# A change to a kernel

A Trainium2 kernel in raw Bass. Each change is traced through the code before it is run; then its result is given, and at the end why.

## The inputs

From the reference program:

~~~python
kernel_name = 'mk_gps_d1_gnn_r32_4b149e'
~~~

The reference program's inputs, by name, type and shape:

~~~text
x: float32 [3125, 256]
src: int32 [53125]
dst: int32 [53125]
edge_type_400: int32 [53125]
L0_gnn_rel1: float32 [400, 256]
L0_gnn_W_in1: float32 [256, 256]
L0_gnn_W_out1: float32 [256, 256]
L0_gnn_W_loop1: float32 [256, 256]
L0_gnn_b1: float32 [256]
L0_gnn_rel2: float32 [400, 256]
L0_gnn_W_in2: float32 [256, 256]
L0_gnn_W_out2: float32 [256, 256]
L0_gnn_W_loop2: float32 [256, 256]
L0_gnn_b2: float32 [256]
L0_gnn_res: float32 [1]
L0_gnn_mu_w: float32 [256, 256]
L0_gnn_mu_b: float32 [256]
L0_mix_Wq: float32 [4, 256, 256]
L0_mix_Wk: float32 [4, 256, 256]
L0_mix_Wv: float32 [4, 256, 256]
L0_mix_Wo: float32 [4, 256, 256]
L0_mix_bo: float32 [4, 256]
L0_mix_ln1_g: float32 [4, 256]
L0_mix_ln1_b: float32 [4, 256]
L0_mix_W1: float32 [4, 256, 1024]
L0_mix_b1: float32 [4, 1024]
L0_mix_W2: float32 [4, 1024, 256]
L0_mix_b2: float32 [4, 256]
L0_mix_ln2_g: float32 [4, 256]
L0_mix_ln2_b: float32 [4, 256]
L0_ffn_sW1: float32 [256, 256]
L0_ffn_sb1: float32 [256]
L0_ffn_sW2: float32 [256, 128]
L0_ffn_sb2: float32 [128]
L0_ffn_sW3: float32 [128, 256]
L0_ffn_sb3: float32 [256]
L0_ffn_eW1: float32 [4, 256, 128]
L0_ffn_eb1: float32 [4, 128]
L0_ffn_eW2: float32 [4, 128, 64]
L0_ffn_eb2: float32 [4, 64]
L0_ffn_eW3: float32 [4, 64, 256]
L0_ffn_eb3: float32 [4, 256]
L0_ffn_gW: float32 [256, 4]
L0_ffn_gb: float32 [4]
~~~

## The kernel

This version passes the check below. Parts that the changes do not touch are left out, as marked.

~~~python
from contextlib import ExitStack
import numpy as np
import concourse.bass as bass
from concourse import mybir
F32 = mybir.dt.float32
I32 = mybir.dt.int32
ALU = mybir.AluOpType
ACT = mybir.ActivationFunctionType
AX = mybir.AxisListType.X
ds = bass.ds
P = 128
D = 256
KC = D // P
T = 125
EP = P
GT = 5
HEADS, DH = 8, 32
# ... lines 18 to 21 left out
RING = 8
SLOTS = 4
# ... lines 24 to 32 stand in the diff
    E = io["src"].shape[0]
    L, _, FF = io["L0_mix_W1"].shape
    FC = FF // P
    NT = N // T
    NG = NT // GT
# ... lines 38 to 43 left out
    at_joint, at_group, steps = {}, {}, sum(STEPS_FRONT)
    for lay in range(L):
        at_joint[lay] = steps
# ... lines 47 to 53 left out
    RU, UW, BU = RING // UNIT, WIN // UNIT, BLOCK // UNIT
# ... lines 55 to 63 left out
    SCALE = float(DH) ** -0.25
# ... lines 65 to 69 left out
    KM = 8
# ... lines 71 to 77 left out
    with ExitStack() as ctx:
        def sb(name, shape, dt=F32):
            return ctx.enter_context(nc.sbuf_tensor(name, shape, dt))
        def sem(name):
            return ctx.enter_context(nc.semaphore(name))
        def bank(name):
            return ctx.enter_context(nc.psum_tensor(name, [P, 512], F32))
        ps_seg = [bank("ps_seg0"), bank("ps_seg1")]
        ps_hid = [bank("ps_hid0"), bank("ps_hid1")]
        ps_dn, ps_kv, ps_x1, ps_x2 = bank("ps_down"), bank("ps_kv"), bank("ps_x1"), bank("ps_x2")
        def halves(b):
            return [b[:, 0:D], b[:, D:2 * D]]
        ps_down, ps_b, (ps_turn_a, ps_q) = halves(ps_dn), halves(ps_x1), halves(ps_x2)
        ps_qT = [(ps_x2, 0), (ps_x2, 1), (ps_x1, 0), (ps_x1, 1), (ps_x2, 0)]
        ps_two, ps_turn = [ps_dn, ps_kv], [ps_x1, ps_x2]
        xres = sb("xres", [T, NT, D])
        qT_all = sb("qT_all", [P, NT, KC * T])
        accp = sb("acc", [P, 2 * NT, AW])
        acc = accp[0:T]
        wqkv = sb("wqkv", [P, KC, 3 * D])
        wo = sb("wo", [P, KC, D])
        wff = sb("wff", [P, 2 * KC * FF])
        w1 = wff[:, 0:KC * FF].rearrange("p (c f) -> p c f", c=KC)
        w2 = wff[:, KC * FF:].rearrange("p (f d) -> p f d", f=FC)
        ln1p = sb("ln1p", [P, 2, KC])
# ... lines 103 to 119 left out
        ones = sb("ones", [P, P])
        head_mask = sb("head_mask", [P, P])
        zeros = sb("zeros", [T, AW])
        xh = sb("xh", [T, GT, D])
        hT = sb("hT", [P, GT, KC, T])
        gT = sb("gT", [P, 2, FC, T])
        xha = sb("xha", [T, 2, D])
        hTa = sb("hTa", [P, 2, KC, T])
        kv5p = sb("kv5", [P, GT, 2 * KC, P + 1])
# ... lines 129 to 136 stand in the diff
        ctxacc = sb("ctxacc", [P, KC, P + 1])
        ctxm, ctxT = kdiag, sb("ctxT", [P, KC, P])
# ... lines 139 to 142 left out
        mv = sb("mv", [T, GT, 2])
        var = sb("var", [T, GT])
        seed = sb("seed", [T, GT], I32)
# ... lines 146 to 151 stand in the diff
        flat_s = qT_all[:, :, :].rearrange("p t n -> p (t n)")
        flat_r = rg[:, :, :].rearrange("p r d -> p (r d)")
# ... lines 154 to 190 left out
        part = sb("part", [T, 1])
# ... lines 192 to 251 left out
        s_xha = sem("front_xh_ready")
        s_tra = counted("front_xh_transposed", 2)
        s_hTa = counted("front_hT_ready", 1)
        s_kv = sem("kv_done")
        s_kve = counted("kv_copied", 1)
        s_q = counted("q_done", 2)
        s_qe = counted("q_copied", 1)
        s_km = sem("kmax_dve")
        s_kmT = sem("kmax_transposed")
        s_kdg = sem("kmax_diagonal")
        s_kmB = sem("kmax_spread")
        s_ks = sem("k_shifted")
        s_ke = sem("k_exp")
        s_kf = sem("context_fade_ready")
        s_ctx = counted("context_done", 1)
        s_cacc = counted("context_added", 1)
        s_qd = sem("q_dve")
        s_qs = sem("q_shifted")
        s_qx = sem("q_exp")
        s_qn = sem("q_normed")
        s_qtr = counted("q_transposed", 1)
        s_qTe = counted("qT_copied", 1)
# ... lines 274 to 278 left out
        s_ao = counted("attention_done", 1)
# ... lines 280 to 285 left out
        s_gel = counted("gelu_done", 2)
        s_fo = counted("ffn_done", 1)
        s_xf = counted("x_ffn_added", 1)
# ... lines 289 to 324 left out
        class Chain:
            def __init__(self, eng, s, base=0):
                self.eng, self.s, self.base, self.n = eng, s, base, 0
# ... lines 328 to 335 left out
        def inv_sqrt(dve, chain, variance, v, bits, y, t, between=lambda: None):
# ... lines 337 to 350 left out
        def norm_stats(dve, chain, rows, between=lambda: None):
# ... lines 352 to 374 left out
        def transpose_rows(pe, dst, rows):
            for c in range(KC):
                ins = pe.transpose(dst[:, c * T:(c + 1) * T], rows[:, c * P:(c + 1) * P], ident[0:T, 0:T])
            return ins
        def pair(j):
            return j // 2 * 2, min(j // 2 * 2 + 2, GT)
# ... lines 381 to 394 left out
        def is_last(gi):
            return gi == NG - 1
        def is_first(gi):
            return gi == 0
        def marks(lay, gi):
            n = STEPS_GROUP[lay][gi] // UNIT
            if lay < L - 1:
                at = dict(up0=2, up1=4, down0=5, up2=7, down1=8, up3=10, down2=11, up4=13, down3=14, ctx=15, end=16)
# ... lines 403 to 412 stand in the diff
        for name, cols in (("mu", KC * D), ("sW1", KC * D), ("sW2", KC * P), ("sW3", D), ("eW1", NX * KC * P),
                           ("eW2", NX * EH2), ("eW3", NX * D), ("gW", KC * NX)):
            offs[name] = (at, at + cols)
            at += cols
        assert at <= 2 * KC * FF
# ... lines 418 to 452 left out
        def load_w1(eng, lay):
            eng.dma_start(w1, rows_of(io["L0_mix_W1"][lay])).then_inc(s_w1, 16)
            eng.dma_start(b1p[:, :], columns(io["L0_mix_b1"][lay]),
                         allow_slow_non_contiguous=True).then_inc(s_w1, 16)
        def load_w2(eng, lay):
            eng.dma_start(w2, rows_of(io["L0_mix_W2"][lay])).then_inc(s_w2, 16)
# ... lines 459 to 463 left out
        def _(sp):
# ... lines 465 to 498 left out
            for m in range(GL):
                sp.dma_start(rel_d[:, m * D:(m + 1) * D], io[f"L0_gnn_rel{m + 1}"]).then_inc(s_rel, 16)
            load_qkv(sp, 0)
            sp.dma_start(res_b[:, :], io["L0_gnn_res"].partition_broadcast(T)).then_inc(s_par, 16)
            load_wo(sp, 0)
            load_ln2(sp, 0)
            load_b2(sp, 0)
# ... lines 506 to 513 stand in the diff
                        sp.wait_ge(s_edge[u], it * (2 * 16 * UNIT) + 2 * 16 * UNIT)
                    sp.dma_start(rel2_d[ds(it * (RING // BLOCK) + h, 1)].rearrange("o p (s d) -> p (o s) d", d=D),
                                 rg[:, h * BLOCK:(h + 1) * BLOCK, D:]).then_inc(s_r2st[h], 16)
            sp.wait_ge(s_tr, DENSE_LAYER * NT + (DENSE_GROUP + 2) * GT)
            dense_rows(0)
            for st in s_r2st:
                sp.wait_ge(st, 16 * (STEPS2 // RING) + 16)
            for k in range(SLOTS):
                sp.wait_ge(s_h1[k], 16 * (len(range(k, NT, SLOTS)) + 1))
# ... lines 523 to 534 left out
        def _(pool):
# ... lines 536 to 543 left out
            for ch, (at, _end) in enumerate(CHUNKS):
                pool.iota(enum_i[:, ch, :], [[1, EP]], base=at, channel_multiplier=EP)
            pool.iota(iota_i, [[1, T]], base=0, channel_multiplier=0).then_inc(s_ppool, 1)
            pool.wait_ge(s_ppool, 1)
            pool.affine_select(out=ident[:, :], in_=ident[:, :], compare_op=ALU.not_equal, fill=1.0, base=0,
                               pattern=[[-1, P]], channel_multiplier=1)
# ... lines 550 to 556 stand in the diff
            pool.wait_ge(s_tab, 1)
            for g in range(GL):
# ... lines 559 to 634 left out
        def _(dve):
# ... lines 636 to 734 left out
            def edge_units(base, per, first=False):
# ... lines 736 to 751 left out
                def unit():
                    k = done[0]
                    done[0] += 1
                    before = k // UW - 1 if not (first and k < UW) else None
# ... lines 756 to 766 left out
                    else:
                        dve.wait_ge(s_edge[k % RU], (n + 1 + STEPS2 // RING) * (16 * UNIT))
                        at = t0 + k * UNIT
# ... lines 770 to 774 left out
                def upto(k):
                    while done[0] < k:
                        unit()
                def one(most):
                    if done[0] < most:
                        unit()
                def flush():
                    assert done[0] * UNIT == per
                    row_numbers(per // WIN - 1)
                    add(per // WIN - 1)
                return upto, one, flush
# ... lines 786 to 791 stand in the diff
                    self.la = la
                    self.km = Chain(dve, s_km, self.grp * KM + (la + 1))
                    self.qd = Chain(dve, s_qd, self.grp * 3)
                def row(self, j):
                    return x_row(self.ga * GT + j)
                def stats(self, between):
                    hold(dve, s_xr, self.grp + 1)
                    stats_of("a", self.la, self.ga, self.row, between)
                def norm(self, j):
                    dve.wait_ge(s_tra, self.tn + (j + 1 if j else 2))
                    dve.tensor_scalar(xha[:, j % 2, :], self.row(j), mv[:, j, 0:1], rstd[:, j:j + 1], ALU.subtract, ALU.mult)\
                        .then_inc(s_xha, 1)
# ... lines 804 to 815 stand in the diff
                    dve.tensor_tensor(kdiag[:, :, :], ident[:, :].unsqueeze(1).broadcast_to([P, KC, P]),
                                      ktop[:, :].unsqueeze(2).broadcast_to([P, KC, P]), ALU.mult).then_inc(s_kdg, 1)
                    km(dve.tensor_tensor(kdrop[:, :], krun[:, :], ktop[:, :], ALU.subtract))
                    km.wait()
# ... lines 820 to 834 stand in the diff
                def q_max(self):
                    dve.wait_ge(s_qe, self.tn + (GT + 1))
                    self.qd(dve.tensor_reduce(qm[:, :], self.qh, AX, ALU.max))
                def q_shift(self):
                    self.qd.wait()
                    dve.tensor_tensor(self.qh, self.qh, self.qmb, ALU.subtract).then_inc(s_qs, 1)
                def q_sum(self):
                    dve.wait_ge(s_qx, self.grp + 1)
                    self.qd(dve.tensor_reduce(qm[:, :], self.qh, AX, ALU.add))
                    self.qd.wait()
                    self.qd(dve.reciprocal(qm[:, :], qm[:, :]))
                def q_scale(self):
                    self.qd.wait()
                    dve.tensor_tensor(self.qh, self.qh, self.qmb, ALU.mult).then_inc(s_qn, 1)
            class Feed:
                def __init__(self, lay, gi):
                    self.lay, self.gi, self.grp = lay, gi, gi + lay * NG
                    self.tn = (gi + lay * NG) * GT
                def row(self, j):
                    return x_row(self.gi * GT + j)
# ... lines 855 to 857 left out
                def stats(self, between, beside=lambda j: None):
                    def rows(j):
                        beside(j)
                        hold(dve, s_xa, self.tn + (j + 2))
                        return self.row(j)
                    stats_of("b", self.lay, self.gi, rows, between)
                def norm(self, j):
                    dve.wait_ge(s_tr, self.tn + (j + 1))
                    dve.tensor_scalar(xh[:, j, :], self.row(j), mv[:, j, 0:1], rstd[:, j:j + 1], ALU.subtract, ALU.mult)\
                        .then_inc(s_xh, 1)
# ... lines 868 to 872 left out
                def add_ffn(self, j):
                    if j == 0:
                        dve.wait_ge(s_b2, self.grp + 1)
                    dve.wait_ge(s_fo, self.tn + ((j if j < 3 else GT - 1) + 2))
                    dve.tensor_tensor(self.row(j), self.row(j), ps_down[j % 2][0:T, :], ALU.add).then_inc(s_xf, 1)
# ... lines 878 to 910 stand in the diff
                rs(dve.reciprocal(rsum[:, :], ctxacc[:, :, P]))
                rs.wait()
                for c in range(KC):
                    ins = dve.scalar_tensor_tensor(ctxm[:, c, :], ctxacc[:, c, 0:P], rsum[:, c:c + 1],
                                                   head_mask[:, :], ALU.mult, ALU.mult)
# ... lines 916 to 927 stand in the diff
                b.add_attention(0)
# ... lines 929 to 942 stand in the diff
                n = Feed(lay, gi + 1) if not is_last(gi) else None
                m = marks(lay, gi)
                upto(m["up0"])
                if f:
                    f.stats(lambda: one(m["up1"]))
# ... lines 948 to 1034 left out
            def dense(g):
# ... lines 1036 to 1050 left out
                def scale(t, j):
# ... lines 1052 to 1056 left out
                def update(t, j):
                    dve.wait_ge(s_dt, t + (g * NT + 1))
                    v = result(t, j)
                    dve.scalar_tensor_tensor(v, v, res_b[:, 0:1], staged[j % SLOTS][2], ALU.mult, ALU.add).then_inc(s_hn, 1)
                def dense_tile(t, j, first, last):
# ... lines 1062 to 1068 left out
                    dve.tensor_tensor(result(t, j), ps_two[j % 2][0:T, 0:D], gb_b[:, :], ALU.add).then_inc(s_db, 1)
                    if not first:
                        update(t - 1, j - 1)
                scale(0, 0)
                scale(1, 1)
                dense_tiles(dve, dense_tile)
                update(NT - 1, NT - 1)
                hold(dve, s_hn, (g + 1) * NT)
# ... lines 1077 to 1097 stand in the diff
            general(1)
            dense(1)
# ... lines 1100 to 1103 left out
            def stage_h2(gi):
                dve.wait_ge(s_etr, gi * GT + GT)
                dve.tensor_copy(qrow[:, :, :], acc[:, ds(gi * GT, GT), 0:D]).then_inc(s_erow, 1)
            def group_z(gi, last):
                ed = Chain(dve, s_ed, gi * NORM_STEPS + 1)
                def stats(j):
                    hold(dve, s_emz, gi * GT + (j + 2))
                    ed(dve.bn_stats(stat[:, j, :], z_row(gi * GT + j)))
# ... lines 1112 to 1144 left out
            def spread(v):
# ... lines 1146 to 1197 left out
        def _(act):
            start(act, s_hTa, s_kve, s_qe, s_qTe, s_hT, s_gel, s_dT, s_eT, s_exT, s_e1a, s_e2a)
            def copy(dst, src):
                return act.activation(dst, src, ACT.Identity)
            act.wait_ge(s_ln, LN0)
            for t in range(NT):
                ins = act.activation(xres[:, t, :], xres[:, t, :], ACT.Identity, bias=shift_all[:, t:t + 1],
                                     scale=rstd_all[:, t:t + 1])
# ... lines 1206 to 1211 stand in the diff
                def norm_out(self, j):
                    act.wait_ge(s_tra, self.tn + (j + 3))
                    act.wait_ge(s_q, self.tn + (j + 1 if j else 2))
                    for c in range(KC):
                        ins = act.activation(hTa[:, j % 2, c, :], ps_turn_a[:, c * T:(c + 1) * T], ACT.Identity,
                                             bias=ln1p[:, 1, c:c + 1], scale=ln1p[:, 0, c:c + 1])
                    ins.then_inc(s_hTa, 1)
                def kv_out(self, j):
                    if j == 0:
                        act.wait_ge(s_ctx, self.grp + 1)
                    act.wait_ge(s_kv, self.tn + (j + 1))
                    copy(kv5[:, j, :, 0:P], ps_kv[0:T, :].rearrange("p (c d) -> p c d", d=P)).then_inc(s_kve, 1)
                def q_out(self, j):
                    if j == 0:
                        act.wait_ge(s_qtr, self.tn + 1)
                    act.wait_ge(s_q, self.tn + (j + 3))
                    if j < GT - 1:
                        act.wait_ge(s_tra, self.tn + (j + 4))
                    copy(qrow[:, j, :], ps_q[0:T, :]).then_inc(s_qe, 1)
                def k_exp(self):
                    act.wait_ge(s_km, self.grp * KM + (self.la + 8))
# ... lines 1233 to 1242 stand in the diff
                    for j in range(0, GT, 2):
                        z = pair(j)[1]
                        act.wait_ge(s_qtr, self.tn + (z + 1))
                        copy(qT_all[:, self.ga * GT + j:self.ga * GT + z, :],
                             ps_qT[j][0][:, 0:(z - j) * D].rearrange("p (j n) -> p j n", n=D)[:, :, 0:KC * T])\
                            .then_inc(s_qTe, z - j)
            class Feed:
                def __init__(self, lay, gi):
                    self.tn = (gi + lay * NG) * GT
                def norm_out(self, j):
                    z = pair(j)[1]
                    act.wait_ge(s_tr, self.tn + (GT + z))
                    turned = ps_x1[:, 0:(z - j) * D].rearrange("p (j n) -> p j n", n=D)
                    for c in range(KC):
                        ins = act.activation(hT[:, j:z, c, :], turned[:, :, c * T:(c + 1) * T], ACT.Identity,
                                             bias=ln2p[:, 1, c:c + 1], scale=ln2p[:, 0, c:c + 1])
                    ins.then_inc(s_hT, z - j)
                def gelu(self, j):
                    act.wait_ge(s_fo, self.tn + (j if j else 1))
                    for hf in range(2):
                        act.wait_ge(s_up, self.tn * 2 + (2 * j + hf + 1))
                        for f in range(FC // 2):
                            ff = hf * (FC // 2) + f
# ... lines 1266 to 1285 stand in the diff
                else:
                    load_graph(act, GL - 1)
# ... lines 1288 to 1344 left out
            def dense(g):
                def dense_tanh(t, j):
                    act.wait_ge(s_db, t + (g * NT + 3))
                    row = h_new[j % SLOTS] if g == 0 else at_tile(acc, t)[:, 0:D]
                    act.activation(row, row, ACT.Tanh).then_inc(s_dt, 1)
                def dense_tile(t, j, first, last):
# ... lines 1351 to 1353 left out
                    copy(gT[:, j % 2, 4:6, :].rearrange("p f t -> p (f t)"), ps_hid[1][:, 0:2 * T]).then_inc(s_dT, 1)
                    if not first:
                        dense_tanh(t - 1, j - 1)
                dense_tiles(act, dense_tile)
# ... lines 1358 to 1365 stand in the diff
                    act.wait_ge(s_wqkv, (lay + 2) * (5 * 16))
                for gi in range(NG):
                    if dense_before(lay, gi):
                        act.wait_ge(s_ctx, (lay + 1) * NG + gi)
# ... lines 1370 to 1408 left out
        def _(pe):
# ... lines 1410 to 1427 left out
            def edge_units(base, per):
                u0, w0 = base // UNIT, base // WIN
                done = [0]
                def upto(k):
                    while done[0] < k:
# ... lines 1433 to 1438 left out
                        for s in range(u * UNIT, (u + 1) * UNIT):
                            ins = pe.matmul(ps_seg[(base // WIN + w) % 2][0:T, 0:AW], hot[:, s % RING, :], xg[:, s % RING, :],
                                            start=s % WIN == 0, stop=s % WIN == WIN - 1)
# ... lines 1442 to 1447 stand in the diff
                def turn(self, j):
                    if j == 0:
                        pe.wait_ge(s_qTe, self.tn + 1)
                    pe.wait_ge(s_hTa, self.tn + (j + 1))
                    pe.wait_ge(s_xha, self.tn + (j + 1))
                    transpose_rows(pe, ps_turn_a, xha[:, j % 2, :]).then_inc(s_tra, 1)
                def qkv(self, j):
                    pe.wait_ge(s_hTa, self.tn + (j + 2))
                    if j == 0:
                        pe.wait_ge(s_cacc, self.grp + 1)
# ... lines 1458 to 1460 left out
                    ins.then_inc(s_kv, 1)
                    pe.wait_ge(s_qe, self.tn + (j + 1))
                    for c in range(KC):
                        ins = pe.matmul(ps_q[0:T, :], hTa[:, j % 2, c, :], wqkv[:, c, 0:D], start=c == 0, stop=c == KC - 1)
                    ins.then_inc(s_q, 1)
                def k_top(self):
                    pe.wait_ge(s_km, self.grp * KM + (self.la + 5))
                    pe.wait_ge(s_kve, self.tn + (GT + 1))
                    transpose_rows(pe, ps_kv, kmax[:, :]).then_inc(s_kmT, 1)
# ... lines 1470 to 1483 stand in the diff
                    if j == 0:
                        pe.wait_ge(s_qn, self.grp + 1)
                    if j == GT - 1:
                        pe.wait_ge(s_qTe, self.tn + 3)
                    b, half = ps_qT[j]
                    transpose_rows(pe, halves(b)[half], qrow[:, j, :]).then_inc(s_qtr, 1)
            class Feed:
                def __init__(self, lay, gi):
                    self.lay, self.gi = lay, gi
                    self.tn = (gi + lay * NG) * GT
# ... lines 1494 to 1504 left out
                def turn(self, j):
                    pe.wait_ge(s_hT, self.tn + (pair(j)[0] + 1))
                    pe.wait_ge(s_xh, self.tn + (j + 1))
                    transpose_rows(pe, ps_b[j % 2], xh[:, j, :]).then_inc(s_tr, 1)
# ... lines 1509 to 1519 left out
                def down(self, j):
                    pe.wait_ge(s_xf, self.tn + (min(j, 3) + 1))
                    pe.wait_ge(s_gel, self.tn * 2 + (2 * j + 4))
                    for f in range(FC):
# ... lines 1524 to 1561 stand in the diff
                    ins = pe.matmul(ps_kv[:, c * D:(c + 1) * D], ctxT[:, c, :], wo[:, c, :], start=True, stop=c > 0)
# ... lines 1563 to 1580 stand in the diff
                f = Front(lay + 1, gi - 1) if lay < L - 1 and not is_first(gi) else None
                b = Feed(lay, gi)
                n = Feed(lay, gi + 1) if not is_last(gi) else None
# ... lines 1584 to 1654 left out
            def dense(g):
# ... lines 1656 to 1679 left out
                turn_sums(0, 0)
                dense_tiles(pe, dense_tile)
# ... lines 1682 to 1694 stand in the diff
                    if dense_before(lay, gi):
                        general(0)
                        dense(0)
                    iteration(lay, gi, edge_units(at_group[lay, gi], STEPS_GROUP[lay][gi]))
# ... lines 1699 to 1775 left out
def kernel(**inputs):
# ... lines 1777 to 1780 left out
    for name, value in inputs.items():
        a = np.ascontiguousarray(value)
        arrays[name] = a
        io[name] = nc.dram_tensor(name, a.shape, mybir.dt.from_np(a.dtype), kind="ExternalInput").ap()
# ... lines 1785 to 1787 left out
~~~

## The check

Each version is built for the chip and then run in the instruction-level simulator with its race detector on. The run must end, and the outputs must be finite and agree with the reference within bounds. A version can fail by a data race, a semaphore race, a deadlock, NaN or inf, wrong values, a read of memory that it has not written, or a refusal by the build. The simulator fills memory that was never written with NaN and refuses most reads of bytes that still belong to an earlier tile.

## Change 1, to the kernel above

~~~diff
--- before.py
+++ after.py
@@ -24,9 +24,9 @@
 UNIT = 2
 WIN = 8
 BLOCK = 4
-STEPS_FRONT = (16, 16, 16, 8, 8)
-STEPS_JOINT = (0, 32, 32, 40)
-STEPS_GROUP = ((24, 24, 24, 24, 24), (24, 24, 24, 24, 24), (24, 24, 32, 32, 32), (56, 56, 56, 56, 56))
+STEPS_FRONT = (16, 16, 16, 16, 16)
+STEPS_JOINT = (16, 24, 24, 40)
+STEPS_GROUP = ((24, 16, 24, 24, 24), (24, 16, 24, 24, 24), (24, 24, 32, 32, 32), (56, 56, 56, 56, 56))
 DENSE_LAYER, DENSE_GROUP = 2, 2
 def build(nc, io, out):
     N = io["x"].shape[0]
@@ -129,8 +129,10 @@
         kv5 = kv5p[0:T]
         wg = [t.rearrange("p (m c n) -> p m c n", m=3, c=KC) for t in
               (kv5p[:, :, :, :].rearrange("p j c n -> p (j c n)")[:, 0:3 * KC * D], wqkv[:, :, :].rearrange("p c n -> p (c n)"))]
-        k5, v5 = kv5[:, :, 0:KC, 0:P], kv5[:, :, KC:, :]
         qrow = sb("qrow", [T, GT, D])
+        kv5s = [kv5, wff[0:T, 0:GT * 2 * KC * (P + 1)].rearrange("p (j c n) -> p j c n", j=GT, c=2 * KC)]
+        k5s, v5s = [b[:, :, 0:KC, 0:P] for b in kv5s], [b[:, :, KC:, :] for b in kv5s]
+        k5 = k5s[0]
         kmax = sb("kmax", [T, D])
         ktop, krun, kdrop, kfade = (sb(n, [P, KC]) for n in ("ktop", "krun", "kdrop", "kfade"))
         kdiag = sb("kdiag", [P, KC, P])
@@ -146,6 +148,7 @@
         rstd = sb("rstd", [T, GT])
         tmp = sb("tmp", [T, GT])
         norm = qm[:, 0:NT]
+        qrows = [qrow, xh]
         staged = [(xg[0:T, k, 0:D], rg2[0:T, k, :], xh[:, k, :]) for k in range(SLOTS)]
         h_new = [rg2[0:T, SLOTS + k, :] for k in range(SLOTS)]
         flat_g = gT[:, :, :, :].rearrange("p s f t -> p (s f t)")
@@ -403,10 +406,17 @@
             else:
                 at = dict(up0=4, up1=8, down0=9, up2=13, down1=14, up3=18, down2=19, up4=23, down3=24, ctx=24, end=24)
             return {m: -(-n * k // at["end"]) for m, k in at.items()}
+        def front_marks(ga):
+            return [-(-STEPS_FRONT[ga] // UNIT * k // GT) for k in range(1, GT + 1)]
         def joint_marks(la):
             n = STEPS_JOINT[la] // UNIT
-            front = n // 2
-            return [front] + [front + (n - front) * k // 4 for k in (1, 2, 3)] + [n]
+            parts = dict(head=3, tile0=2, tile1=2, tile2=2, tile3=2, tile4=2) if la else {}
+            parts.update(spread=2, ctx=4, turned=1, wo=1, attended=2, end=4)
+            m, k = {}, 0
+            for name, part in parts.items():
+                k += part
+                m[name] = n * k // sum(parts.values())
+            return m
         def dense_before(lay, gi):
             return (lay, gi) == (DENSE_LAYER, DENSE_GROUP)
         offs, at = {}, 0
@@ -506,8 +516,6 @@
             for gi in range(NG):
                 sp.wait_ge(s_xr, gi + 1)
                 sp.dma_start(group_rows(xn_d, gi), x_rows(gi)).then_inc(s_xn_st, 16)
-            load_w1(sp, 0)
-            load_w2(sp, 0)
             with sp.Fori(0, STEPS2 // RING) as it:
                 for h in range(RING // BLOCK):
                     for u in range(h * BU, (h + 1) * BU):
@@ -550,7 +558,8 @@
             pool.affine_select(out=quad_first, in_=quad_first, compare_op=ALU.not_equal, fill=1.0, base=0,
                                pattern=[[-WIN, SCH // WIN], [0, WIN]], channel_multiplier=1)
             pool.memset(xg[:, :, D:AW], 1.0)
-            pool.memset(v5[:, :, :, P:P + 1], 1.0)
+            for v5 in v5s:
+                pool.memset(v5[:, :, :, P:P + 1], 1.0)
             pool.tensor_copy(iota_t[:, :], iota_i).then_inc(s_const, 1)
             pool.memset(zeros[:, :], 0.0)
             pool.memset(acc[:, :, :], 0.0).then_inc(s_zero, 1)
@@ -786,6 +795,7 @@
             def stats_of(kind, lay, gi, rows, between):
                 norm_stats(dve, Chain(dve, s_ln, norm_index(kind, lay, gi) * NORM_STEPS + LN0), rows, between)
             class Front:
+                k5, ps_chain = k5s[0], ps_kv
                 def __init__(self, la, ga):
                     self.ga, self.grp = ga, ga + la * NG
                     self.tn = (ga + la * NG) * GT
@@ -804,12 +814,12 @@
                 def k_max(self, j):
                     self.km.wait()
                     dve.wait_ge(s_kve, self.tn + (j + 2))
-                    so_far = kmax[:, :].rearrange("p (c n) -> p c n", c=KC) if j > 1 else k5[:, 0, :, :]
-                    self.km(dve.tensor_tensor(kmax[:, :].rearrange("p (c n) -> p c n", c=KC), so_far, k5[:, j, :, :], ALU.max))
+                    so_far = kmax[:, :].rearrange("p (c n) -> p c n", c=KC) if j > 1 else self.k5[:, 0, :, :]
+                    self.km(dve.tensor_tensor(kmax[:, :].rearrange("p (c n) -> p c n", c=KC), so_far, self.k5[:, j, :, :], ALU.max))
                 def k_top(self):
                     dve.wait_ge(s_kmT, self.grp + 1)
                     km = self.km
-                    km(dve.tensor_reduce(ktop[:, :], ps_kv[:, 0:KC * T].rearrange("p (c t) -> p c t", c=KC), AX, ALU.max))
+                    km(dve.tensor_reduce(ktop[:, :], self.ps_chain[:, 0:KC * T].rearrange("p (c t) -> p c t", c=KC), AX, ALU.max))
                     km.wait()
                     km(dve.tensor_tensor(ktop[:, :], ktop[:, :], krun[:, :], ALU.max))
                     km.wait()
@@ -820,15 +830,15 @@
                     km(dve.tensor_copy(krun[:, :], ktop[:, :]))
                 def k_shift(self):
                     dve.wait_ge(s_kmB, self.grp + 1)
-                    top = ps_kv[0:T, D:2 * D].rearrange("p (c n) -> p c n", c=KC)
-                    dve.tensor_tensor(k5, k5, top.unsqueeze(1).broadcast_to([T, GT, KC, P]), ALU.subtract).then_inc(s_ks, 1)
+                    top = self.ps_chain[0:T, D:2 * D].rearrange("p (c n) -> p c n", c=KC)
+                    dve.tensor_tensor(self.k5, self.k5, top.unsqueeze(1).broadcast_to([T, GT, KC, P]), ALU.subtract).then_inc(s_ks, 1)
                 def add_context(self):
                     dve.wait_ge(s_ctx, self.grp + 2)
                     dve.wait_ge(s_kf, self.grp + 1)
                     dve.wait_ge(s_cacc, self.grp + 1)
                     for c in range(KC):
                         ins = dve.scalar_tensor_tensor(ctxacc[:, c, :], ctxacc[:, c, :], kfade[:, c:c + 1],
-                                                       ps_kv[:, c * (P + 1):(c + 1) * (P + 1)], ALU.mult, ALU.add)
+                                                       self.ps_chain[:, c * (P + 1):(c + 1) * (P + 1)], ALU.mult, ALU.add)
                     ins.then_inc(s_cacc, 1)
                 qh = qrow[:, :, :].rearrange("p j (h e) -> p (j h) e", e=DH)
                 qmb = qm[:, :].unsqueeze(2).broadcast_to([T, GT * HEADS, DH])
@@ -878,33 +888,69 @@
                     if j == GT - 1:
                         dve.wait_ge(s_xf, self.tn + (GT + 1))
                         dve.sem_inc(s_xr, 1)
-            def front_alone(la, ga, units, upto, one):
-                f = Front(la, ga)
-                f.stats(lambda: one(units // 4))
-                for j in range(2):
-                    f.norm(j)
-                upto(units // 4)
+            class Alone(Front):
+                def __init__(self, la, ga):
+                    super().__init__(la, ga)
+                    self.fresh, self.ps_chain = la > 0 or ga == 0, ps_hid[0]
+                    self.k5 = k5s[0 if la else ga % 2]
+                    self.qh = qrows[0 if la else ga % 2][:, :, :].rearrange("p j (h e) -> p (j h) e", e=DH)
+                def norm(self, j):
+                    dve.wait_ge(s_tra, self.tn + (2 if self.fresh and j == 0 else j + 1))
+                    dve.tensor_scalar(xha[:, (self.tn + j) % 2, :], self.row(j), mv[:, j, 0:1], rstd[:, j:j + 1],
+                                      ALU.subtract, ALU.mult).then_inc(s_xha, 1)
+                def head(self, between):
+                    self.stats(between)
+                    self.norm(0)
+                    self.norm(1)
+            def front_tiles(f, before, after, m, upto, one):
+                if before:
+                    before.k_max(GT - 1)
                 f.norm(2)
+                upto(m[0])
+                if before:
+                    before.q_max()
+                    before.k_top()
+                    before.q_shift()
                 f.norm(3)
+                upto(m[1])
+                if before:
+                    before.k_shift()
                 f.k_max(1)
                 f.norm(4)
-                upto(units // 2)
-                for j in range(2, GT):
-                    f.k_max(j)
+                upto(m[2])
+                if before:
+                    before.q_sum()
+                    before.q_scale()
+                f.k_max(2)
+                if after:
+                    after.stats(lambda: one(m[3]))
+                upto(m[3])
+                f.k_max(3)
+                if after:
+                    after.norm(0)
+                    after.norm(1)
+                upto(m[4])
+                if before:
+                    before.add_context()
+            def front_end(f, m, upto):
+                f.k_max(GT - 1)
+                f.k_top()
                 f.q_max()
-                upto(units // 2 + units // 8)
-                f.k_top()
+                upto(m["spread"])
+                f.k_shift()
                 f.q_shift()
-                upto(units // 2 + units // 4)
-                f.k_shift()
                 f.q_sum()
                 f.q_scale()
+                upto(m["ctx"])
                 f.add_context()
-                upto(units)
             def joint(la, upto, one):
                 m = joint_marks(la)
+                f = Alone(la, NG - 1) if la else fronts[-1]
                 if la:
-                    front_alone(la, NG - 1, m[0], upto, one)
+                    f.head(lambda: one(m["head"]))
+                    upto(m["head"])
+                    front_tiles(f, None, None, [m[f"tile{j}"] for j in range(GT)], upto, one)
+                front_end(f, m, upto)
                 km = Chain(dve, s_km, (la + 1) * (NG * KM) + (la + 1))
                 dve.wait_ge(s_cacc, (la + 1) * NG + 1)
                 rs = Chain(dve, s_cm, la * 2)
@@ -916,12 +962,10 @@
                 rs(ins)
                 km.wait()
                 km(dve.memset(krun[:, :], LOWEST))
-                if la:
-                    upto(m[1])
+                upto(m["turned"])
                 dve.wait_ge(s_ctT, la + 1)
                 dve.tensor_copy(ctxT[:, :, :].rearrange("p c d -> p (c d)"), ps_kv[:, 0:D]).then_inc(s_cmT, 1)
-                if la:
-                    upto(m[2])
+                upto(m["wo"])
                 dve.wait_ge(s_cw, la + 1)
                 dve.tensor_copy(cwo[:, :, :].rearrange("p c d -> p (c d)"), ps_kv[:, :]).then_inc(s_cwr, 1)
                 b = Feed(la, 0)
@@ -929,14 +973,12 @@
                 def beside(j):
                     if j + 1 < GT:
                         b.add_attention(j + 1)
-                b.stats((lambda: one(m[3])) if la else (lambda: None), beside)
+                b.stats(lambda: one(m["attended"]), beside)
                 for j in range(GT):
                     b.norm(j)
-                if la:
-                    upto(m[3])
+                upto(m["attended"])
                 b.add_b2()
-                if la:
-                    upto(m[4])
+                upto(m["end"])
             def iteration(lay, gi, upto, one):
                 f = Front(lay + 1, gi - 1) if lay < L - 1 and not is_first(gi) else None
                 b = Feed(lay, gi)
@@ -1077,21 +1119,22 @@
                 if g == 0:
                     dve.wait_ge(s_azero, NT)
             at = 0
+            fronts = [Alone(0, ga) for ga in range(NG)]
+            fronts[0].head(lambda: None)
             for ga, per in enumerate(STEPS_FRONT):
                 upto, one, _ = edge_units(at, per, first=ga == 0)
-                front_alone(0, ga, per // UNIT, upto, one)
+                front_tiles(fronts[ga], None if ga == 0 else fronts[ga - 1], None if is_last(ga) else fronts[ga + 1],
+                            front_marks(ga), upto, one)
                 at += per
-            joint(0, None, None)
             for lay in range(L):
-                if lay:
-                    upto, one, flush = edge_units(at_joint[lay], STEPS_JOINT[lay])
-                    joint(lay, upto, one)
+                upto, one, _ = edge_units(at_joint[lay], STEPS_JOINT[lay])
+                joint(lay, upto, one)
                 for gi in range(NG):
                     if dense_before(lay, gi):
                         flush()
                         general(0)
                         dense(0)
-                        dve.memset(v5[:, :, :, P:P + 1], 1.0)
+                        dve.memset(v5s[0][:, :, :, P:P + 1], 1.0)
                     upto, one, flush = edge_units(at_group[lay, gi], STEPS_GROUP[lay][gi], first=dense_before(lay, gi))
                     iteration(lay, gi, upto, one)
             flush()
@@ -1206,6 +1249,7 @@
                 if t % GT == GT - 1:
                     ins.then_inc(s_xr, 1)
             class Front:
+                k5, qrow = k5s[0], qrows[0]
                 def __init__(self, la, ga):
                     self.ga, self.grp, self.la = ga, ga + la * NG, la
                     self.tn = (ga + la * NG) * GT
@@ -1233,10 +1277,10 @@
                     act.wait_ge(s_cacc, self.grp + 1)
                     act.activation(kfade[:, :], kdrop[:, :], ACT.Exp, scale=SCALE).then_inc(s_kf, 1)
                     act.wait_ge(s_ks, self.grp + 1)
-                    act.activation(k5, k5, ACT.Exp, scale=SCALE).then_inc(s_ke, 1)
+                    act.activation(self.k5, self.k5, ACT.Exp, scale=SCALE).then_inc(s_ke, 1)
                 def q_exp(self):
                     act.wait_ge(s_qs, self.grp + 1)
-                    act.activation(qrow[:, :, :], qrow[:, :, :], ACT.Exp, scale=SCALE).then_inc(s_qx, 1)
+                    act.activation(self.qrow[:, :, :], self.qrow[:, :, :], ACT.Exp, scale=SCALE).then_inc(s_qx, 1)
                 def qT_out(self):
                     if self.la:
                         act.wait_ge(s_ao, self.tn + (GT + 1 - NT))
@@ -1266,20 +1310,75 @@
                             ins = act.activation(gT[:, j % 2, ff, :], ps_hid[hf][:, f * T:(f + 1) * T],
                                                  ACT.Gelu, bias=b1p[:, ff:ff + 1])
                         ins.then_inc(s_gel, 1)
-            def front_alone(la, ga):
-                f = Front(la, ga)
-                f.norm_out(0)
-                for j in range(GT):
-                    f.kv_out(j)
-                    f.q_out(j)
-                    if j + 1 < GT:
-                        f.norm_out(j + 1)
+            class Alone(Front):
+                def __init__(self, la, ga):
+                    super().__init__(la, ga)
+                    self.fresh = la > 0 or ga == 0
+                    self.kv5, self.k5 = (t[0 if la else ga % 2] for t in (kv5s, k5s))
+                    self.qrow = qrows[0 if la else ga % 2]
+                    self.back = 0 if la else min(ga, 1)
+                def norm_out(self, j):
+                    act.wait_ge(s_tra, self.tn + (j + 3))
+                    act.wait_ge(s_q, self.tn + (2 if self.fresh and j == 0 else j + 1))
+                    for c in range(KC):
+                        ins = act.activation(hTa[:, (self.tn + j) % 2, c, :], ps_x1[:, c * T:(c + 1) * T], ACT.Identity,
+                                             bias=ln1p[:, 1, c:c + 1], scale=ln1p[:, 0, c:c + 1])
+                    ins.then_inc(s_hTa, 1)
+                def kv_out(self, j):
+                    if j == 0:
+                        act.wait_ge(s_ctx, self.grp + 1 - self.back)
+                    act.wait_ge(s_kv, self.tn + (j + 1))
+                    copy(self.kv5[:, j, :, 0:P], ps_two[(self.tn + j) % 2][0:T, :].rearrange("p (c d) -> p c d", d=P))\
+                        .then_inc(s_kve, 1)
+                def q_out(self, j):
+                    if j == 0:
+                        act.wait_ge(s_qtr, self.tn + 1 - self.back * GT)
+                    act.wait_ge(s_q, self.tn + (j + 3))
+                    copy(self.qrow[:, j, :], ps_q[0:T, :]).then_inc(s_qe, 1)
+                def qT_out(self, j):
+                    z = pair(j)[1]
+                    if self.la and j == 0:
+                        act.wait_ge(s_ao, self.tn + (GT + 1 - NT))
+                    act.wait_ge(s_qtr, self.tn + (z + 1))
+                    copy(qT_all[:, self.ga * GT + j:self.ga * GT + z, :],
+                         ps_hid[1][:, 0:(z - j) * D].rearrange("p (j n) -> p j n", n=D)[:, :, 0:KC * T]).then_inc(s_qTe, z - j)
+            def front_tiles(f, before, after):
+                f.norm_out(1)
+                f.kv_out(0)
+                f.q_out(0)
+                f.norm_out(2)
+                f.kv_out(1)
+                f.q_out(1)
+                if before:
+                    before.q_exp()
+                f.norm_out(3)
+                f.kv_out(2)
+                f.q_out(2)
+                if before:
+                    before.k_exp()
+                f.norm_out(4)
+                f.kv_out(3)
+                f.q_out(3)
+                if before:
+                    before.qT_out(0)
+                f.kv_out(4)
+                f.q_out(4)
+                if after:
+                    after.norm_out(0)
+                if before:
+                    before.qT_out(2)
+                    before.qT_out(4)
+            def front_end(f):
+                f.k_exp()
                 f.q_exp()
-                f.k_exp()
-                f.qT_out()
+                for j in range(0, GT, 2):
+                    f.qT_out(j)
             def joint(la):
+                f = Alone(la, NG - 1)
                 if la:
-                    front_alone(la, NG - 1)
+                    f.norm_out(0)
+                    front_tiles(f, None, None)
+                front_end(f)
                 act.wait_ge(s_q, (la + 1) * NT + 2)
                 if la < L - 1:
                     load_qkv(act, la + 1)
@@ -1358,8 +1457,13 @@
                 dense_tanh(NT - 1, NT - 1)
             act.wait_ge(s_wqkv, 5 * 16)
             act.wait_ge(s_tab, 1)
+            fronts = [Alone(0, ga) for ga in range(NG)]
+            fronts[0].norm_out(0)
             for ga in range(NG):
-                front_alone(0, ga)
+                front_tiles(fronts[ga], None if ga == 0 else fronts[ga - 1], None if is_last(ga) else fronts[ga + 1])
+            act.wait_ge(s_ctx, NG)
+            load_w1(act, 0)
+            load_w2(act, 0)
             for lay in range(L):
                 joint(lay)
                 if lay < L - 1:
@@ -1442,6 +1546,7 @@
                         ins.then_inc(s_seg, 1)
                 return upto
             class Front:
+                kv5, ps_chain = kv5s[0], ps_kv
                 def __init__(self, la, ga):
                     self.la, self.grp = la, ga + la * NG
                     self.tn = (ga + la * NG) * GT
@@ -1470,14 +1575,14 @@
                 def k_spread(self):
                     pe.wait_ge(s_kdg, self.grp + 1)
                     for c in range(KC):
-                        ins = pe.matmul(ps_kv[0:T, D + c * P:D + (c + 1) * P], ones[:, 0:T], kdiag[:, c, :], start=True,
+                        ins = pe.matmul(self.ps_chain[0:T, D + c * P:D + (c + 1) * P], ones[:, 0:T], kdiag[:, c, :], start=True,
                                         stop=True)
                     ins.then_inc(s_kmB, 1)
                 def context(self):
                     pe.wait_ge(s_ke, self.grp + 1)
                     for c in range(KC):
                         for j in range(GT):
-                            ins = pe.matmul(ps_kv[:, c * (P + 1):(c + 1) * (P + 1)], kv5[:, j, c, 0:P], kv5[:, j, KC + c, :],
+                            ins = pe.matmul(self.ps_chain[:, c * (P + 1):(c + 1) * (P + 1)], self.kv5[:, j, c, 0:P], self.kv5[:, j, KC + c, :],
                                             start=j == 0, stop=j == GT - 1)
                     ins.then_inc(s_ctx, 1)
                 def turn_q(self, j):
@@ -1524,38 +1629,95 @@
                         ins = pe.matmul(ps_down[j % 2][0:T, :], gT[:, j % 2, f, :], w2[:, f, :],
                                         start=f == 0, stop=f == FC - 1)
                     ins.then_inc(s_fo, 1)
-            def front_alone(la, ga, units, upto):
-                f = Front(la, ga)
-                f.turn(0)
+            class Alone(Front):
+                def __init__(self, la, ga):
+                    super().__init__(la, ga)
+                    self.ga, self.ps_chain = ga, ps_hid[0]
+                    self.kv5, self.qrow = kv5s[0 if la else ga % 2], qrows[0 if la else ga % 2]
+                def turn(self, j):
+                    if self.la and j == 0:
+                        pe.wait_ge(s_qTe, self.tn + 1)
+                    pe.wait_ge(s_hTa, self.tn + (j + 1))
+                    pe.wait_ge(s_xha, self.tn + (j + 1))
+                    transpose_rows(pe, ps_x1, xha[:, (self.tn + j) % 2, :]).then_inc(s_tra, 1)
+                def qkv(self, j):
+                    pe.wait_ge(s_hTa, self.tn + (j + 2))
+                    if self.la and j == 0:
+                        pe.wait_ge(s_cacc, self.grp + 1)
+                        pe.wait_ge(s_xf, self.la * NT + 1)
+                    if self.tn + j:
+                        pe.wait_ge(s_kve, self.tn + j)
+                    for c in range(KC):
+                        ins = pe.matmul(ps_two[(self.tn + j) % 2][0:T, :], hTa[:, (self.tn + j) % 2, c, :], wqkv[:, c, D:],
+                                        start=c == 0, stop=c == KC - 1)
+                    ins.then_inc(s_kv, 1)
+                    pe.wait_ge(s_qe, self.tn + (j + 1))
+                    for c in range(KC):
+                        ins = pe.matmul(ps_q[0:T, :], hTa[:, (self.tn + j) % 2, c, :], wqkv[:, c, 0:D], start=c == 0,
+                                        stop=c == KC - 1)
+                    ins.then_inc(s_q, 1)
+                def k_top(self):
+                    pe.wait_ge(s_km, self.grp * KM + (self.la + 5))
+                    pe.wait_ge(s_cacc, self.grp + 1)
+                    if self.la:
+                        pe.wait_ge(s_gel, self.la * (2 * NT) + 2)
+                    transpose_rows(pe, ps_hid[0], kmax[:, :]).then_inc(s_kmT, 1)
+                def turn_q(self, j):
+                    if j == 0:
+                        pe.wait_ge(s_qn, self.grp + 1)
+                    pe.wait_ge(s_qTe, self.tn + (pair(j)[0] + 1))
+                    transpose_rows(pe, halves(ps_hid[1])[j % 2], self.qrow[:, j, :]).then_inc(s_qtr, 1)
+            def front_tiles(f, before, after, m, upto):
+                f.turn(1)
                 f.qkv(0)
-                f.turn(1)
-                upto(units // 4)
+                if before:
+                    before.k_top()
+                upto(m[0])
+                f.turn(2)
                 f.qkv(1)
-                f.turn(2)
+                if before:
+                    before.k_spread()
+                upto(m[1])
+                f.turn(3)
                 f.qkv(2)
-                f.turn(3)
-                upto(units // 2)
+                upto(m[2])
+                f.turn(4)
                 f.qkv(3)
-                f.turn(4)
+                if before:
+                    before.context()
+                    before.turn_q(0)
+                    before.turn_q(1)
+                upto(m[3])
                 f.qkv(4)
-                upto(units // 2 + units // 8)
+                if after:
+                    after.turn(0)
+                if before:
+                    before.turn_q(2)
+                    before.turn_q(3)
+                upto(m[4])
+                if before:
+                    before.turn_q(4)
+            def front_end(f, m, upto):
                 f.k_top()
-                upto(units // 2 + units // 4)
                 f.k_spread()
+                upto(m["spread"])
                 f.context()
                 for j in range(GT):
                     f.turn_q(j)
-                upto(units)
+                upto(m["ctx"])
             def joint(la, upto):
                 m = joint_marks(la)
+                f = Alone(la, NG - 1)
                 if la:
-                    front_alone(la, NG - 1, m[0], upto)
+                    upto(m["head"])
+                    f.turn(0)
+                    front_tiles(f, None, None, [m[f"tile{j}"] for j in range(GT)], upto)
+                front_end(f, m, upto)
                 pe.wait_ge(s_cm, la * 2 + 2)
                 for c in range(KC):
                     ins = pe.transpose(ps_kv[:, c * P:(c + 1) * P], ctxm[:, c, :], ident[:, :])
                 ins.then_inc(s_ctT, 1)
-                if la:
-                    upto(m[1])
+                upto(m["turned"])
                 pe.wait_ge(s_wo, (la + 1) * 32)
                 pe.wait_ge(s_cmT, la + 1)
                 for c in range(KC):
@@ -1563,18 +1725,15 @@
                     if c == 0:
                         pe.matmul(ps_kv[:, 0:D], head_mask[0:1, :], bo_b[0:1, :], start=False, stop=True)
                 ins.then_inc(s_cw, 1)
-                if la:
-                    upto(m[2])
+                upto(m["wo"])
                 b = Feed(la, 0)
                 pe.wait_ge(s_qTe, (la + 1) * NT + 1)
                 for j in range(GT):
                     b.attend(j)
-                if la:
-                    upto(m[3])
+                upto(m["attended"])
                 for j in range(GT):
                     b.turn(j)
-                if la:
-                    upto(m[4])
+                upto(m["end"])
                 pe.wait_ge(s_w1, (la + 1) * 32)
                 pe.wait_ge(s_w2, (la + 1) * 16)
             def iteration(lay, gi, upto):
@@ -1682,13 +1841,14 @@
                 pe.wait_ge(s_db, (g + 1) * NT + 2)
             at = 0
             pe.wait_ge(s_wqkv, 5 * 16)
+            fronts = [Alone(0, ga) for ga in range(NG)]
+            fronts[0].turn(0)
             for ga, per in enumerate(STEPS_FRONT):
-                front_alone(0, ga, per // UNIT, edge_units(at, per))
+                front_tiles(fronts[ga], None if ga == 0 else fronts[ga - 1], None if is_last(ga) else fronts[ga + 1],
+                            front_marks(ga), edge_units(at, per))
                 at += per
-            joint(0, None)
             for lay in range(L):
-                if lay:
-                    joint(lay, edge_units(at_joint[lay], STEPS_JOINT[lay]))
+                joint(lay, edge_units(at_joint[lay], STEPS_JOINT[lay]))
                 if lay < L - 1:
                     pe.wait_ge(s_wqkv, (lay + 2) * (5 * 16))
                 for gi in range(NG):
~~~

### Trace

1. The hunks in order.
 - Constants: the step split, with `STEPS_JOINT[0]` now 16.
 - Buffers: `kv5s[1]` is a view of `wff`, `k5s`/`v5s` follow, and `qrows = [qrow, xh]`.
 - `front_marks`, and `joint_marks` with named marks.
 - SP drops `load_w1`/`load_w2` of layer 0. Pool sets ones in both `v5s`.
 - DVE: `Front` takes `k5`/`ps_chain`; new `Alone`, `front_tiles`, `front_end`; joints always carry edges.
 - ACT: the same classes, and the layer 0 weight loads after `act.wait_ge(s_ctx, NG)`.
 - PE: the same. Turns go to `ps_x1`, k/v to `ps_two`, q to `ps_q`, the k chain to `ps_hid[0]`, turned q to `ps_hid[1]`.

2. Totals. Front 64 to 80, joints 104 to 104, groups 664 to 648: 832 both times. Steps before `dense` at (2,2): before, 64+0+120+32+120+32+24+24 = 416; after, 80+16+112+24+112+24+24+24 = 416. Every entry is a multiple of 8, so windows and ring slots stay aligned.

3. Marks. `front_marks` with 8 units gives 2, 4, 5, 7, 8. `joint_marks(0)` gives spread 1, ctx 3, turned 4, wo 4, attended 5, end 8. Layer 3 with 20 units gives head 2, tiles 3, 5, 6, 8, 9, then 11, 14, 14·20//27-style values resolved as turned 14, wo 15, attended 17, end 20. (For turned: 20·20//27 = 14.) DVE and PE use the same function.

4. Size of the view. It needs 5·4·129 = 2580 columns of `wff`. `gT[:, j % 2, 4:6, :]` needs FC at least 6, and FC//2 slices of 125 in one bank allow at most 8, so `wff` has at least 3072 columns. It fits, and no SBUF is added. Its last dims match those of `kv5p`, so the operand forms are unchanged.

5. Does `load_w1` overwrite live k/v? Groups 1 and 3 use `kv5s[1]`. `s_ctx` starts at 1, so 5 means that contexts 0 to 3 are done. Group 3's shift and exp precede its context. ACT issues the DMA after that wait, and PE waits for `s_w1`/`s_w2` at the end of `joint(0)`. The pool ones precede the `s_const` increment and lie before every context. Closed by `act.wait_ge(s_ctx, NG)`.

6. Initial counts follow from the names: `s_tra` 2, `s_q` 2, the others used here 1. With global tile g = tn + j, `norm` waits for `s_tra` ≥ g+1, which means turn g-2 is done: the same half of `xha`. `norm_out` waits for `s_q` ≥ g+1, which means q of g-2 is done: the same half of `hTa`. A switch of parity from `Front` (j%2) to `Alone` (g%2), as at la=2 with tn=70, could reuse the wrong half. `fresh` waits for all earlier tiles (tn+2), and `Front` does so at j=0 on the way back. Closed.

7. PSUM in the tiles.
 - `ps_x1`: `turn` waits for `s_hTa` ≥ g+1, so the prior `norm_out` has read it.
 - `ps_two[g % 2]`: `s_kve` ≥ g means copy g-2 is done.
 - `ps_q`: `s_qe` ≥ g+1 means the previous q was copied. The removed `s_tra` wait in `q_out` guarded a transpose in bank `ps_x2`; turns now go to `ps_x1`, so nothing is left to guard.
 - `ps_hid[0]`: `k_top` waits for `s_cacc` ≥ grp+1, the previous context added. `k_spread` follows `s_kdg`, after DVE's read. `context` follows `s_ke`, after `k_shift`.
 - `ps_hid[1]`: `turn_q(0)` needs all earlier copies, `turn_q(2)` needs tn+3, `turn_q(4)` needs tn+5. ACT copies by pairs, adding 2, 2, 1.
 The Trainium skill's PSUM page asks for guarding by bank and quadrant, and these waits guard whole banks.

8. Banks at the borders. For la>0, `ps_dn` waits for `s_xf` ≥ la·NT+1, `ps_kv` for `s_cacc`, `ps_hid` for `s_gel` ≥ la·2NT+2 and `ps_x1` for `s_qTe`. On leaving, does `up` write `ps_hid[0]` while DVE still adds the context? PE waits for `s_cm`, which DVE raises after that add, and for `s_qTe` ≥ (la+1)·NT+1, which covers ACT's reads of `ps_hid[1]`. Closed. What earlier setup did in these banks lies in left-out lines.

9. Reused SBUF. `q_out(0)` for ga=2 waits for `s_qtr` ≥ tn+1-5 = 6, so group 0's five turns are done. `kv_out(0)` waits for `s_ctx` ≥ 2, so group 0's context is done. `xh` as group 3's q is last read by `turn_q(4)` in group 4's tiles; `Feed.norm` writes it after DVE waited for attention, which PE issues later, and the skill's TensorE page gives matmuls program order in start and end. `kmax` is rewritten by `f.k_max(1)` after DVE waited for `s_kmT`. `kdiag` is rewritten after `s_kmB`, `kdrop` after `s_kf`. `mv`/`rstd` are rewritten by `after.stats`, behind its wait on `s_ln`, which covers `f.norm(4)` on the same queue.

10. Do two groups mix in one chain? `s_km` gains four from `k_max` and four from `k_top` per group. DVE runs `before.k_max(4)`, `before.k_top`, `before.k_shift` and only then `f.k_max(1)`, whose base is grp·8+1. `s_qd` gains three, all from `before` within one trip. Norm statistics keep the order of groups: group 4's are made in trip 3 and `joint(0)` does not repeat them. Increments stay in order.

11. Deadlock, middle trip.
 - `before.k_top` on PE follows `f.qkv(0)` and needs `before.k_max(4)`, DVE's first line.
 - `k_spread` needs `s_kdg`, given after DVE's units 0 and 1. DVE's units 2 and 3 fit the ring.
 - The add behind unit 5 needs window 0, which PE completes at m[1], after `k_spread`; nothing in between needs a later DVE step.
 - ACT `q_exp` after `q_out(1)` needs `q_shift`; DVE `q_sum` follows it.
 - PE `context` needs `k_exp`, after `q_out(2)`, which needs only `qkv(2)`.
 - `turn_q(2)` needs `qT_out(0)`, after `q_out(3)`; `qkv(3)` was issued already.
 - `after.turn(0)` needs `after.norm(0)`, after DVE's m[3], which PE has reached.
 - `turn_q(4)` follows m[4] and needs `qT_out(2)`, for which ACT only needed `after.turn(0)`, issued earlier. No cycle.
 The first trip lacks `before`, the last lacks `after`; both only drop waits.

12. Deadlock, joints. In layer 3, DVE's `upto(14)` reaches unit 13, whose add needs window 2, units 8 to 11, while PE stopped at 11. PE needs `s_ke`, `s_qn` and copies to go on; DVE gave the shift and q scale before `upto(m["ctx"])`, so PE moves. In `b.stats`, unit 16 needs PE's unit 12, done with PE at 15 before `attend`. The old layer 3 marks there were also 15 and 17 (10+5, 10+7), so this interleaving has not moved. For la=0, the add behind unit 5 needs units 0 to 3, done at turned = 4. For la=1, wo 9 and attended 10 cross no window.

13. Groups of 16 steps give marks of ceil(k/2): window 0 is done by the mark with k=7, and unit 4 first comes at k=10, leaving more room than 24 steps did. Names: `fronts` is bound before `joint` is called, class bodies read enclosing names, and DVE's later memset uses `v5s[0]`, the buffer that `wg` overwrites.

14. Forecast. No fault was found. The riskiest new access is the k/v of groups 1 and 3 in `wff` before the weights arrive, closed by `act.wait_ge(s_ctx, NG)` ahead of `load_w1(act, 0)`. The remaining doubt is in the left-out setup lines. The version should pass.

Verdict before the run: it passes the check (chance of passing: 82 in 100).

### Result

The version passed the check. It also gave the right result on a Trainium2 chip.

## Why change 1 passed

A near version failed with a data race:

~~~text
RaceCondition: Single-core race (core 0)
READ(kmax) without proper synchronization with prior op WRITE(kmax) which is DVE instruction #430, but this READ is only synchronized with DVE instructions through #429.
Prior Instruction I-1910 : DVE TensorTensor wait:S[kv_copied]>=25 out=[dt.float32@kmax_set:[[256, 125], [1, 256]]] in=[dt.float32@kmax_set:[[256, 125], [1, 256]], dt.float32@kv5_set+1548:[[2580, 125], [129, 2], [1, 128]]] op=AluOpType.max  update:S[kmax_dve]++1
[cut]
~~~

From that version to this one:

~~~diff
--- before.py
+++ after.py
@@ -946,5 +946,5 @@
             def joint(la, upto, one):
                 m = joint_marks(la)
-                f = Alone(la, NG - 1)
+                f = Alone(la, NG - 1) if la else fronts[-1]
                 if la:
                     f.head(lambda: one(m["head"]))
~~~

The near version breaks at the hand-over of group 4 from the pipelined loop to `joint(0)` on DVE. `front_tiles` runs `k_max(1)` to `k_max(3)`; `front_end` then runs `k_max(4)`, which reads and rewrites `kmax`. Its `km.wait()` belongs to a `Chain` whose constructor sets its count `n` to 0.

`f = Alone(la, NG - 1) if la else fronts[-1]` keeps the object already used, so the chain has counted three increments above its base 4·8+1 = 33. For `la > 0`, one object runs both parts.

The near version built a new `Alone` there, with a new chain at count 0. Its message fits: the unordered write waits for `kv_copied` ≥ 25 = 20+3+2 and reads `kv5` at element 1548 = 3·4·129, so it is `k_max(3)` of group 4. The reader is not named; likely it is `k_max(4)` in `front_end`. The body of `Chain.wait` is left out, so the value it waited for there is likely 33 rather than 36.

The rule is on the skill's VectorE page: the DRAIN does not make a same-engine read after write safe without a semaphore. PE and ACT may build a fresh `Alone` in `joint(0)`, since their printed classes hold no chain.

The trace in hindsight. The forecast was right, but no step reached the deciding line. Step 10 checked that groups do not mix in a chain and step 13 only that `fronts` is bound; neither asked whether group 4's chain count survives into `front_end`.

Step 10's "all from `before` within one trip" is false: group 4's three `s_qd` increments come through `f` in `front_end`. Step 11's "ACT only needed `after.turn(0)`" is false: before and in `qT_out(2)`, ACT also needs `qkv(4)` and `turn_q(2)` and `turn_q(3)`; all are issued before `turn_q(4)`, so no cycle follows. Step 6's "the others used here 1" is too wide: `s_gel`, used in step 8, is `counted("gelu_done", 2)`, and `s_xha` and `s_kv` are plain `sem`; the bounds that the trace draws do not rest on it for these three.

Step 12's layer 3 closure leaned on the old marks 15 and 17, with the attention lines left out. The pass settles that doubt, and step 8's about setup, for this run.

To carry over. When a stage is split so that its tail runs in another function, check, wherever an object counts semaphore increments, that the tail uses the same object or one whose base includes the earlier increments; a rebuilt one waits from its base again.
